# A change to a kernel

A Trainium2 kernel in Tile. Each change is traced through the code before it is run; then its result is given, and at the end why.

## The reference

~~~python
import numpy as np
import jax
import jax.numpy as jnp
def _softmax(x, axis=-1):
    return jax.nn.softmax(x, axis=axis)
def _gelu(x):
    return jax.nn.gelu(x, approximate=True)
def _silu(x):
    return jax.nn.silu(x)
def _sigmoid(x):
    return jax.nn.sigmoid(x)
def _layernorm(x, axis=-1, eps=1e-05):
    m = jnp.mean(x, axis=axis, keepdims=True)
    v = jnp.var(x, axis=axis, keepdims=True)
    return (x - m) / jnp.sqrt(v + eps)
def _scatter_add(tgt, idx, src, axis=0):
    return tgt.at[idx].add(src)
def _segment_sum(src, seg, n):
    return jax.ops.segment_sum(src, seg, n)
kernel_name = 'mk_gnn_preln_d1_gnn_r8_49c34e'
def setup_inputs(seed: int=0):
    np.random.seed(seed)
    _w = jnp.asarray
    def _rec_inputs():
        import jax
        import jax.numpy as jnp
        _gk = jax.random.key(seed)
        x = -0.000202 + 1 * jax.random.normal(jax.random.fold_in(_gk, 1), (12500, 128), jnp.float32)
        _s = jax.random.randint(jax.random.fold_in(_gk, 2), (200000,), 0, 12500, jnp.int32)
        _d = jax.random.randint(jax.random.fold_in(_gk, 3), (200000,), 0, 12500, jnp.int32)
        _loop = jnp.arange(12500, dtype=jnp.int32)
        src = jnp.concatenate([_s, _d, _loop])
        dst = jnp.concatenate([_d, _s, _loop])
        _o = jnp.argsort(dst, stable=True)
        src = src[_o]
        dst = dst[_o]
        edge_attr_64 = 0.000155561 + 1.00019 * jax.random.normal(jax.random.fold_in(_gk, 11), (412500, 64), jnp.float32)
        return (x, src, dst, edge_attr_64)
    x, src, dst, edge_attr_64 = _rec_inputs()
    def _L0_gnn_setup():
        import jax, jax.numpy as jnp
        import numpy as np
        N_NODES, N_EDGES = (6250, 75000)
        NODE_DIM, EDGE_DIM = (128, 64)
        H, HD = (4, 32)
        key = jax.random.key(seed)
        k = jax.random.split(key, 6)
        node_features = jax.random.normal(k[0], (N_NODES, NODE_DIM), jnp.float32)
        edge_indices = jax.random.randint(k[1], (2, N_EDGES), 0, N_NODES, jnp.int32)
        edge_features = jax.random.normal(k[2], (N_EDGES, EDGE_DIM), jnp.float32)
        W_node = jax.random.normal(k[3], (H * HD, NODE_DIM), jnp.float32) / np.sqrt(NODE_DIM).astype(np.float32)
        W_edge = jax.random.normal(k[4], (H * HD, EDGE_DIM), jnp.float32) / np.sqrt(EDGE_DIM).astype(np.float32)
        a = jax.random.normal(k[5], (H, 3 * HD), jnp.float32)
        return {'node_features': node_features, 'edge_indices': edge_indices, 'edge_features': edge_features, 'W_node': W_node, 'W_edge': W_edge, 'a': a}
    _L0_gnn_all = _L0_gnn_setup()
    _L0_gnn_in = {k: v for k, v in _L0_gnn_all.items() if k in ('W_node', 'W_edge', 'a')}
    del _L0_gnn_all
    return {'x': x, 'src': src, 'dst': dst, 'edge_attr_64': edge_attr_64, 'L0_gnn_W_node': _L0_gnn_in['W_node'], 'L0_gnn_W_edge': _L0_gnn_in['W_edge'], 'L0_gnn_a': _L0_gnn_in['a']}
def reference(x, src, dst, edge_attr_64, L0_gnn_W_node, L0_gnn_W_edge, L0_gnn_a):
    import jax
    import jax.numpy as jnp
    def _L0_gnn_ref(node_features, edge_indices, edge_features, W_node, W_edge, a):
        import jax, jax.numpy as jnp
        import numpy as np
        N_NODES, N_EDGES = (6250, 75000)
        NODE_DIM, EDGE_DIM = (128, 64)
        H, HD = (4, 32)
        num_nodes = node_features.shape[0]
        num_edges = edge_indices.shape[1]
        h = (node_features @ W_node.T).reshape(num_nodes, H, HD)
        e = (edge_features @ W_edge.T).reshape(num_edges, H, HD)
        src, tgt = (edge_indices[0], edge_indices[1])
        h_src = h[src]
        h_tgt = h[tgt]
        att_in = jnp.concatenate([h_src, h_tgt, e], axis=-1)
        att = jnp.sum(att_in * a, axis=-1)
        att = jnp.where(att > 0, att, 0.2 * att)
        m = jnp.maximum(jax.ops.segment_max(att, tgt, num_segments=num_nodes), 0.0)
        ex = jnp.exp(att - m[tgt])
        ones = jnp.ones((num_edges,), node_features.dtype)
        deg = jax.ops.segment_sum(ones, tgt, num_segments=num_nodes)
        denom = jax.ops.segment_sum(ex, tgt, num_segments=num_nodes) + (num_edges - deg)[:, None] * jnp.exp(-m)
        w = ex / denom[tgt]
        h_prime = jax.ops.segment_sum(w[:, :, None] * h_src, tgt, num_segments=num_nodes)
        return h_prime.reshape(num_nodes, H * HD)
    edge_index = jnp.stack([src, dst])
    h = jnp.maximum(_layernorm(x, axis=-1), 0.0)
    x = x + _L0_gnn_ref(h, edge_index, edge_attr_64, L0_gnn_W_node, L0_gnn_W_edge, L0_gnn_a)
    return x
_drawn_inputs = setup_inputs
def setup_inputs(seed=0):
    import zlib
    import numpy as np
    out = dict(_drawn_inputs(seed))
    spreads = {}
    factors = {}
    for name, (base, spread) in spreads.items():
        noise = np.random.default_rng([zlib.crc32(name.encode()), seed]).standard_normal(out[name].shape)
        drawn = base * np.exp(spread * noise) if base else spread * noise
        out[name] = jnp.asarray(drawn.astype(out[name].dtype))
    for name, factor in factors.items():
        out[name] = (out[name] * factor).astype(out[name].dtype)
    return out
~~~

## The kernel

This version passes the check below. Parts that the changes do not touch are left out, as marked.

~~~python
from contextlib import ExitStack
import concourse.bass as bass
import concourse.tile as tile
from concourse import mybir
from concourse.bass import ds
from concourse.masks import make_identity
from concourse._compat import with_exitstack
F32 = mybir.dt.float32
BF16 = mybir.dt.bfloat16
I32 = mybir.dt.int32
U8 = mybir.dt.uint8
AF = mybir.ActivationFunctionType
OP = mybir.AluOpType
AX = mybir.AxisListType
ENG = mybir.EngineType
P = 128
N = 12500
D = 128
E = 412500
K = 64
H = 4
HD = D // H
T = 7
CE = T * P
CT = 2 * T
NCH = -(-E // CE)
LAST = -(-(E - (NCH - 1) * CE) // P)
SB = 4
CB = 2 * SB - 1
NBT = -(-NCH // CB)
# ... lines 31 to 35 left out
MC = MB * CB
W = 32
RING = 4
AHEAD = 4
EARLY = 4
NB = -(-N // P)
NQ = NB * (P // W)
# ... lines 43 to 49 stand in the diff
AW = HD + 3
HB = HD + 1
EROW = H * AW
ROW = EROW + H
RUN = 256
BUF = max(CE, MC * 2 * AW, CB * H * AW)
BANKS = 2
BIG = 2.0**100
ROWSEMS = 8
# ... lines 59 to 65 left out
SPAN = NEXT * ROW + HALFROW
BLOCK = W * 2 * SPAN + ROW
def tiles_of(c):
    return 0 if c >= NCH else T if c < NCH - 1 else LAST
# ... lines 70 to 73 left out
def merges():
    pairs = [(b, b + MB - 1) for b in range(0, NBT - ALONE, MB)]
    return pairs + [(b, b) for b in range(len(pairs) * MB, NBT)]
def merge_of(b):
    return next((i, j) for i, j in merges() if i <= b <= j)
def chunks_of(first, last):
    return chunk_of(last + 1) - chunk_of(first)
def base_of(b):
    return sum(4 * n for _, n, behind in parts() if behind < b)
def parts():
    got, b0 = [], 0
    for n in [GB] * (NB // GB - 1) + [GB - GB // 2, GB // 2]:
        last = (b0 + n) * P + 2 * W
        b = next((b for _, b in merges() if chunk_of(b + 1) * CE * N >= last * E), NBT - 1)
        got.append((b0, n, b if b0 + n < NB else NBT - 1))
        b0 += n
# ... lines 90 to 95 left out
def kernel_body(
    ctx: ExitStack,
    tc: tile.TileContext,
    x: bass.AP,
    ends: bass.AP,
    dstc: bass.AP,
    ef: bass.AP,
    w_node: bass.AP,
    w_edge: bass.AP,
    a_col: bass.AP,
    out: bass.AP,
):
    nc = tc.nc
    NG = -(-NC2 // P)
    const = ctx.enter_context(tc.tile_pool(name="const", bufs=1))
    dram = ctx.enter_context(tc.tile_pool(name="dram", bufs=1, space=bass.MemoryType.DRAM))
    padded = dram.tile([NB * P + 1, ROW], F32, name="table")
    table = padded[:NB * P, :]
    near = dram.tile([NB * P, H], F32, name="near")
# ... lines 115 to 117 left out
    ident = const.tile([P, P], F32, name="ident")
    make_identity(nc, ident)
    rsame = const.tile([P, W], F32, name="rsame")
    tsel = const.tile([P, P // W], F32, name="tsel")
    riota = const.tile([P, W], F32, name="riota")
    nc.gpsimd.iota(riota, pattern=[[1, W]], base=0, channel_multiplier=0,
                   allow_small_or_imprecise_dtypes=True)
    eps = const.tile([P, 1], F32, name="eps")
    nc.gpsimd.memset(eps, EPS)
    rcol = const.tile([P, 1], F32, name="rcol")
    pid_c = const.tile([P, 1], I32, name="pid_c")
# ... lines 129 to 138 stand in the diff
    new = const.tile([P, NC2], F32, name="new")
    shared = const.tile([P, NC2], I32, name="shared")
    q0 = shared[0:1, :]
    q_rel = shared[W:W + 1, :]
    least_b = const.tile([1, NBT, CB + 1], I32, name="least_b")
    wa3 = const.tile([P, SB, R], F32, name="wa3")
    ext = const.tile([P, NG, 2], F32, name="ext")
# ... lines 146 to 164 left out
    row_sems = [tc.alloc_semaphore(f"rows{k}") for k in range(ROWSEMS)]
    row_done = [0] * ROWSEMS
    indices = ctx.enter_context(tc.tile_pool(name="indices", bufs=AHEAD))
    opening = ctx.enter_context(tc.tile_pool(name="ring0", bufs=1))
    second = ctx.enter_context(tc.tile_pool(name="ring1", bufs=1))
    def index(b):
        t = indices.tile([P, CB, 2, T], I32, name="ends")
        nc.sync.dma_start(t.rearrange("p q w t -> p (q w t)"), ends[:, chunk_of(b) * 2 * T:(chunk_of(b) + CB) * 2 * T])
        return t
    with (
        tc.manual_schedule(),
        tc.tile_pool(name="prep3", bufs=2) as p3,
        tc.tile_pool(name="prep1", bufs=1) as p1,
        tc.tile_pool(name="prep2", bufs=2) as p2,
        tc.tile_pool(name="prep_ps1", bufs=1, space=bass.MemoryType.PSUM) as pp1,
# ... lines 180 to 191 stand in the diff
        for s in range(2):
            nc.scalar.dma_start(we[:, s, :], w_edge)
        ac = p1.tile([P, 3], F32, name="ac")
        nc.scalar.dma_start(ac, a_col)
        first = p1.tile([P, 1], F32, name="first")
        nc.scalar.activation(first, eps, AF.Sqrt)
        pid = p1.tile([P, 1], I32, name="pid")
# ... lines 199 to 209 left out
        nc.vector.memset(wall, 0.0)
        nc.vector.memset(fresh, 1)
        tn = p1.tile([P, NB, H], F32, name="tn")
        loaded = []
        def load_extents():
            for g in range(NG):
                n = min(P, NC2 - g * P)
                dch = p3.tile([P, XB, D], F32, name="xg", bufs=5).rearrange("p b d -> p (b d)")[:, :CE].bitcast(I32)
                nc.sync.dma_start(dch[:n, :], dstc[g * P:g * P + n, :])
                loaded.append(dch)
        def lines():
            t = p3.tile([P, XB, D], F32, name="xg", bufs=5).rearrange("p b d -> p (b d)")
            return t[:, :NC2], t[:, NC2:2 * NC2]
        def extent(g):
            n = min(P, NC2 - g * P)
            dch = loaded[g]
            pen = p3.tile([P, XB, ROW], F32, name="rows").rearrange("p b d -> p (b d)")[:, :CE + 1]
            rise = p3.tile([P, XB, D], F32, name="xg", bufs=5).rearrange("p b d -> p (b d)")[:, :CE - 1].bitcast(I32)
            nc.vector.memset(pen[:, ::CE], -BIG)
            nc.vector.tensor_tensor(rise[:n, :], dch[:n, 1:], dch[:n, :CE - 1], op=OP.subtract)
            nc.vector.tensor_scalar(pen[:n, 1:CE], rise[:n, :], 0.0, -BIG, op0=OP.not_equal, op1=OP.mult)
            nc.sync.dma_start(pens[g * P:g * P + n, :], pen[:n, :])
            nc.vector.tensor_reduce(ext[:n, g, 0:1], dch[:n, :], AX.X, OP.min)
            nc.vector.tensor_reduce(ext[:n, g, 1:2], rise[:n, :], AX.X, OP.min)
        class Rows:
            pass
        sizes = [XS, 2 * XS] + [XB] * ((NB - 3 * XS) // XB)
# ... lines 237 to 255 stand in the diff
                u = Rows()
                u.s, u.i0, u.m = s, i0, min(XS, n - i0)
                s.units.append(u)
            return s
        def measure(u):
            s = u.s
            for i in range(u.i0, u.i0 + u.m):
                nc.vector.bn_stats(s.stats[:, i, :, :].rearrange("p a b -> p (a b)"), s.x[:, i, :])
            if u is not s.units[-1]:
                return
            n = s.n
            tot = p2.tile([P, XB, 2], F32, name="tot", bufs=5)
            nc.vector.tensor_tensor(tot[:, :n, :], s.stats[:, :n, 0, 1:], s.stats[:, :n, 1, 1:], op=OP.add)
            dif = p2.tile([P, XB], F32, name="dif", bufs=5)
            nc.vector.tensor_tensor(dif[:, :n], s.stats[:, :n, 0, 1], s.stats[:, :n, 1, 1], op=OP.subtract)
            nc.vector.scalar_tensor_tensor(dif[:, :n], dif[:, :n], D / 4.0, dif[:, :n], op0=OP.mult, op1=OP.mult)
            nc.vector.tensor_tensor(dif[:, :n], dif[:, :n], tot[:, :n, 1], op=OP.add)
            s.mean2, s.var = tot[:, :n, 0], dif[:, :n]
            measured.append(s)
        def root(s):
            n = s.n
            s.rstd = p2.tile([P, XB], F32, name="rstd", bufs=5)
            nc.scalar.activation(s.rstd[:, :n], s.var, AF.Sqrt, bias=eps, scale=1.0 / D)
            rooted.append(s)
        def deviate(s):
            n = s.n
            nc.vector.reciprocal(s.rstd[:, :n], s.rstd[:, :n])
            s.shift = p2.tile([P, XB], F32, name="shift", bufs=5)
            nc.vector.scalar_tensor_tensor(s.shift[:, :n], s.mean2, -0.5, s.rstd[:, :n], op0=OP.mult, op1=OP.mult)
        def normalize(u):
            s = u.s
            u.hn = p2.tile([P, XS, D], F32, name="hn", bufs=3)
            for i in range(u.m):
                k = slice(u.i0 + i, u.i0 + i + 1)
                if i == XS - 1 and u.i0 < 2 * XS:
                    nc.vector.tensor_scalar(u.hn[:, i, :], s.x[:, k, :].rearrange("p b d -> p (b d)"),
                                            s.rstd[:, k], s.shift[:, k], op0=OP.mult, op1=OP.add)
                else:
                    nc.scalar.activation(u.hn[:, i, :], s.x[:, k, :].rearrange("p b d -> p (b d)"), AF.Identity,
                                         scale=s.rstd[:, k], bias=s.shift[:, k])
        def turn(u):
            pt = pps.tile([P, XS, P], F32, name="pt")
            for i in range(u.m):
                nc.tensor.transpose(pt[:, i, :], u.hn[:, i, :], ident)
            u.pt = pt
        def keep_turned(u):
            u.hT = p2.tile([P, XS, P], F32, name="hT", bufs=3)
            nc.vector.tensor_scalar(u.hT[:, :u.m, :], u.pt[:, :u.m, :], 0.0, None, op0=OP.max)
        def project(u):
            u.ph = pps.tile([P, XS, ROW], F32, name="ph")
            for i in range(u.m):
# ... lines 307 to 318 stand in the diff
            nc.vector.tensor_copy(tn[:, s.b0:s.b0 + s.n, :], s.rows[:, :s.n, EROW:])
        def keep_near():
            pn = pp1.tile([NB, H, P], F32, name="pn")
            for h in range(H):
                nc.tensor.transpose(pn[:, h, :], tn[:, :, h], ident)
# ... lines 324 to 331 stand in the diff
            if len(groups) < len(sizes):
                s = load_rows(starts[len(groups)], sizes[len(groups)])
                groups.append(s)
                units.extend(s.units)
        for _ in range(5):
            load_next()
        ahead = 8
        for u in units[:ahead - 2]:
# ... lines 340 to 349 left out
        pw = pp1.tile([P, D], F32, name="pw")
        nc.tensor.transpose(pw, wn, ident)
        wall_h = wall[:, :EROW].rearrange("p (h k) -> p h k", h=H)
        nc.vector.tensor_copy(wall_h[:, :, :HD], pw.rearrange("p (h d) -> p h d", h=H))
# ... lines 354 to 356 left out
        nc.vector.tensor_copy(wall[:, EROW:], pa[:, H:])
# ... lines 358 to 364 left out
        def chunk_ranges():
# ... lines 366 to 370 left out
            for k in range(2):
                for g in range(NG):
                    n = min(P, NC2 - g * P)
                    nc.tensor.matmul(pb[k][:, g * P:g * P + n], ext[:n, g, k:k + 1].to_broadcast([n, P]),
                                     ident[:n, :n], start=True, stop=True)
# ... lines 376 to 387 left out
            nc.vector.tensor_scalar(least_b[:, :, :CB], bi[0:1, :NBT * CB].rearrange("o (b c) -> o b c", c=CB),
# ... lines 389 to 396 left out
            later, last = lines()
            nc.vector.tensor_scalar(bl, bi, W - 1, None, op0=OP.bitwise_and)
            nc.vector.tensor_copy(last, bl)
            nc.vector.tensor_scalar(later, last, rcol, None, op0=OP.is_gt)
            yield
            nc.vector.tensor_tensor(qn, qn, later, op=OP.add)
            nc.vector.memset(new[:, 0:1], -BIG)
            nc.vector.tensor_tensor(new[:, 1:], qn[:, 1:], qn[:, :NC2 - 1], op=OP.not_equal)
            nc.vector.memset(last, 1.0)
            nc.vector.tensor_copy(last[:, :NCH - 1], new[:, 1:NCH])
            yield
            nc.vector.tensor_scalar(new[:, 1:], new[:, 1:], -BIG, None, op0=OP.mult)
# ... lines 409 to 415 stand in the diff
        while k < len(units):
            for s in rooted:
                deviate(s)
            rooted.clear()
            if 0 <= k:
                project(units[k])
            if k + 2 < len(units):
                normalize(units[k + 2])
            for s in measured:
                root(s)
            measured.clear()
            if full:
                write(full)
            if k + 2 < len(units):
                turn(units[k + 2])
                u = units[k + 2]
                if u is u.s.units[-1]:
                    load_next()
            full = keep_rows(units[k]) if 0 <= k else None
            for _ in range(1 if k < whole - 4 else 3):
                if done < min(k + ahead + 1, len(units)) and (done < whole or k >= whole - 4):
                    measure(units[done])
                    done += 1
            if k + 2 < len(units):
                keep_turned(units[k + 2])
            if k == whole - 4:
                load_extents()
                early += [index(b) for b in range(2, AHEAD)]
            if k == whole:
                keep_near()
            if k >= whole:
                for _ in range(2):
                    next(ranges, None)
            k += 1
        for _ in ranges:
            pass
    stack = ctx.enter_context(ExitStack())
    work = stack.enter_context(tc.tile_pool(name="work", bufs=1))
    rings = [opening, second] + [stack.enter_context(tc.tile_pool(name=f"ring{k}", bufs=1)) for k in range(2, RING)]
    ps = stack.enter_context(tc.tile_pool(name="ps", bufs=1, space=bass.MemoryType.PSUM))
    bank = ps.tile([P, T * R + W + GB * 4 + MC * 2 + (LEVELS - 1) * T * CB], F32, name="exr")
# ... lines 457 to 461 left out
    z_ps = ps.tile([2 * R, CE], F32, name="z")
    sums_ps = ps.tile([P, 4 * RUN], F32, name="pa")
    wide_ps = sums_ps.rearrange("p (g c) -> p g c", g=2)[:, :, :SPAN]
    more_ps = ps.tile([P, 512], F32, name="more")
# ... lines 466 to 470 left out
    nc.scalar.copy(rows_ps, riota)
# ... lines 472 to 477 left out
    def load(s):
        c0 = s.c0
        s.eft = work.tile([P, SB, CE], F32, name="eft")
        nc.sync.dma_start(s.eft, ef[c0 * K:c0 * K + SB * P, :].rearrange("(j p) e -> p j e", p=P))
    def load_near(s):
        _, at = nc.values_load_multi_w_load_instructions(
            least_b[0:1, s.b, :s.chunks], engines=[ENG.SP], min_val=0, max_val=(NB * P - W) * NODE,
            skip_runtime_bounds_check_because="a dst is at most N, and N + W at most NB * P")
        for i, v in enumerate(at):
# ... lines 487 to 490 left out
    def spread(s):
        landed(nc.scalar, f"near{s.b}", near_sems, near_done, s.b % 2, lw[:, :, :])
        n = W * H // 2
        s.pick = pick
        if s.b == NBT - 1:
            s.pick = rings[NBT % RING].tile([P, T * CB, ROW], F32, name="hs").rearrange("p i c -> p (i c)")[
                :, :T * CB * n].rearrange("p (t q k) -> p t q k", t=T, q=CB)
        nc.scalar.copy(s.pick[:, :, :s.chunks, :], lw[:, None, :s.chunks, :n].to_broadcast([P, T, s.chunks, n]))
    def choose(s):
        nc.vector.tensor_tensor(
            away.rearrange("p (q t) -> p q t", t=T), s.ends[:, :, 1, :],
            floor[:, s.c0:s.c0 + CB, None].to_broadcast([P, CB, T]), op=OP.subtract)
# ... lines 503 to 505 left out
        for k in range(LEVELS):
            n = W * H >> (k + 1)
            bit = (bits_ps[:, k, :] if k < LEVELS - 1 else odd).rearrange("p (q t) -> p t q", t=T)[:, :, :s.chunks]
            if k:
                more = s.pick[:, :, :s.chunks, n:2 * n]
            else:
                more = lw[:, None, :s.chunks, n:].to_broadcast([P, T, s.chunks, n])
            nc.vector.copy_predicated(s.pick[:, :, :s.chunks, :n], bit[:, :, :, None].to_broadcast([P, T, s.chunks, n]), more)
# ... lines 514 to 527 stand in the diff
            hold = nc.gpsimd.memset(gate, 0.0)
            tc.add_manual_dep(hold.ins, behind.ins.name,
                              mybir.DependencyInfo(mybir.DependencyClass.Sync, mybir.DependencyReason.DATA))
        for t, q in s.tiles:
            n = rows_of(s.c0 + q, t)
            load = nc.gpsimd.indirect_dma_start(
                out=s.hs[:n, t * CB + q, :], out_offset=None, in_=table[:, :],
                in_offset=bass.IndirectOffsetOnAxis(ap=s.ends[:n, q, 0, t:t + 1], axis=0))
            if s.b == NBT - 1 and t >= EARLY:
                by_itself(load, "late", late_sems, late_done, 0)
            else:
                by_itself(load, f"rows{s.b}", row_sems, row_done, s.b % ROWSEMS)
# ... lines 540 to 544 left out
    def landed(engine, group, sems, done, k, *what):
        wait = engine.wait_ge(sems[k], done[k], synchronizes=[engine.lower_ap(w) for w in what])
        tc.declare_no_dep(wait.ins, group=group, reason="the semaphore counts these loads")
        tc.declare_fence(wait.ins, group=group)
    def load_pen(s):
        s.pen = pen_sb
        rows = pens[s.c0:s.c0 + CB, :]
        nc.sync.dma_start(s.pen[:CB * H, :], rows[:, None, :].to_broadcast([CB, H, CE + 1]))
# ... lines 553 to 555 left out
    def on_half(s, step):
        tc.declare_no_dep(step.ins, group=f"z{s.b + 1}", reason="the next batch has the other 32 partitions")
        tc.add_manual_dep(step.ins, s.made.ins.name, mybir.DependencyInfo(mybir.DependencyClass.Sync, mybir.DependencyReason.DATA))
    def begin(s):
        s.z = z_ps[s.b % 2 * R:(s.b % 2 + 1) * R, :]
        for part in (slice(0, HALF), slice(HALF, CE)):
# ... lines 562 to 565 left out
    def mark(s):
        s.hot = hot
        if s.b == NBT - 1:
# ... lines 569 to 571 left out
        dst = s.ends[:, :, 1, :]
        nc.vector.tensor_scalar(dk.rearrange("p (q t) -> p q t", t=T), dst, W - 1, None, op0=OP.bitwise_and)
        key = work.tile([P, CB * T], F32, name="key")
        nc.vector.tensor_scalar(key, away, float(W), float(W), op0=OP.is_ge, op1=OP.mult)
        nc.vector.tensor_tensor(key, key, dk, op=OP.add)
        for q0 in range(0, s.chunks, 2):
            n = min(2, s.chunks - q0)
            k = key[:, q0 * T:(q0 + n) * T].rearrange("p (q t) -> p q t", t=T)
            nc.vector.tensor_tensor(s.hot[:, :, q0:q0 + n, :].rearrange("p t q r -> p q t r"),
# ... lines 581 to 590 stand in the diff
        s.zst = work.tile([P, T, R], F32, name="zst")
        s.att = work.tile([P, BUF], F32, name="a")[:R, :CE]
        s.up = ps.tile([P, BANKS * 512], F32, name="up")[:R, :CE]
        s.m = work.tile([P, BUF], F32, name="m")[:R, :CE]
        s.both = work.tile([P, 2, T, R], F32, name="both")
    def weigh_part(s, t0, t1, before):
        zst, att, up, m, both = s.zst, s.att, s.up, s.m, s.both
        own = s.hs[:, :, :EROW].rearrange("p (t q) (h k) -> p t q h k", t=T, h=H)[:, t0:t1, :s.chunks, :, AW - 1]
# ... lines 599 to 605 left out
        for g in range(NQT):
            on_half(s, nc.vector.tensor_tensor(grouped(up, g), grouped(s.z, g),
                                               zst[g * R:(g + 1) * R, t0:t1, :], op=OP.add))
        z = s.z[:, e0:e1]
        nc.vector.tensor_scalar(att[:, e0:e1], up[:, e0:e1], 0.2, None, op0=OP.mult)
        on_half(s, nc.vector.tensor_tensor(z, up[:, e0:e1], att[:, e0:e1], op=OP.max))
        on_half(s, nc.vector.tensor_tensor_scan(up[:, e0:e1], s.pen[:, e0:e1], z, 0.0, op0=OP.add, op1=OP.max))
        mp = m[:, e0:e1]
        nc.vector.tensor_tensor_scan(mp[:, ::-1], s.pen[:, e1:e0:-1], up[:, e0:e1][:, ::-1], 0.0, op0=OP.add, op1=OP.max)
        on_half(s, nc.vector.tensor_tensor(att[:, e0:e1], z, mp, op=OP.subtract))
        for g in range(NQT):
            nc.scalar.activation(both[g * R:(g + 1) * R, 0, t0:t1, :], grouped(att, g), AF.Exp)
        if before:
            collect(before)
        for g in range(NQT):
            nc.vector.scalar_tensor_tensor(both[g * R:(g + 1) * R, 1, t0:t1, :], grouped(s.pen[:, 1:], g), -1.0 / BIG,
                                           grouped(up, g), op0=OP.mult, op1=OP.mult)
        nc.vector.transpose(ex_ps[:, t0:t1, :].rearrange("p t r -> p (t r)"),
                            both[:, 0, t0:t1, :].rearrange("p t r -> p (t r)"))
        nc.vector.transpose(zst[:, t0:t1, :].rearrange("p t r -> p (t r)"),
                            both[:, 1, t0:t1, :].rearrange("p t r -> p (t r)"))
        nc.vector.tensor_copy(own, zst[:, t0:t1, :s.chunks * H].rearrange("p t (q h) -> p t q h", h=H))
    def end_in_parts(s):
        nc.vector.memset(s.pen[:, EARLY * P:EARLY * P + 1], -BIG)
        spans = ((0, EARLY), (EARLY, T))
# ... lines 631 to 634 left out
        nc.vector.tensor_copy(breaks[:, :, 0], new[:, s.c0:s.c0 + s.chunks])
        sums = []
        def keep(i):
            nc.scalar.copy(r[:, :, 1 + i::len(spans)], sums[i])
        for i, (t0, t1) in enumerate(spans):
            if i:
                landed(nc.vector, "late", late_sems, late_done, 0, s.hs[:, EARLY * CB:, :], s.ends[:, :, :, :])
# ... lines 642 to 648 left out
            held = [min(tiles_of(s.c0 + q), t1) for q in range(s.chunks)]
# ... lines 650 to 658 left out
    def multiply(s, q, t0, t1):
        rows = s.hs[:, :, :EROW].rearrange("p (t q) (h k) -> p q t h k", q=CB, h=H)[:, q, t0:t1, :, :HB]
        nc.vector.tensor_tensor(
            rows, rows, ex_ps[:, t0:t1, q * H:(q + 1) * H, None].to_broadcast([P, t1 - t0, H, HB]), op=OP.mult)
    def add_up(s, pa, q, t0, t1):
        for t in range(t0, t1):
            for h in range(H):
                scattered[s.b] = nc.tensor.matmul(
                    pa[h * W:(h + 1) * W, q * AW:(q + 1) * AW], s.hot[:, t, q, :],
                    s.hs[:, t * CB + q, h * AW:(h + 1) * AW],
                    start=(t == t0), stop=(t == t1 - 1), tile_position=(0, h * W))
    def scatter(s):
        ex = ex_ps[:, :, :CB * H].rearrange("p t (q h) -> p t q h", h=H)
        flat = s.hs.rearrange("p i c -> p (i c)")
        for t in range(T):
            rows = s.hs[:, t * CB:(t + 1) * CB, :EROW].rearrange("p q (h k) -> p q h k", h=H)[:, :, :, :HB]
            nc.vector.tensor_tensor(rows, rows, ex[:, t, :, :, None].to_broadcast([P, CB, H, HB]), op=OP.mult)
            for g in range(2):
                at = (t * CB + g * NEXT) * ROW + g * HALFROW
# ... lines 678 to 680 left out
    def pass_on(s):
        stage = work.tile([P, 2, SPAN], F32, name="stage")
        nc.scalar.copy(stage, wide_ps)
        nc.scalar.dma_start(wide[:P * 2 * SPAN].rearrange("(p k) -> p k", p=P), stage.rearrange("p g c -> p (g c)"))
    def turn_sums(s):
        turned = work.tile([P, CB, AW], F32, name="turned")
        s.sums = turned.rearrange("p q d -> p d q")
        blocks = wide.rearrange("(q m) -> q m", q=SB)[:, :W * 2 * SPAN].rearrange("q (i k) -> i q k", i=W)
        for h in range(H):
            cut = SB if h < H // 2 else NEXT
            for g, q in ((0, slice(0, cut)), (1, slice(cut, CB))):
                at = g * (SPAN - HALFROW) + h * AW
                nc.scalar.dma_start(turned[h * W:(h + 1) * W, q, :],
                                    blocks[:, q.start - g * NEXT:q.stop - g * NEXT, at:at + AW])
    merged, scattered = {}, {}
    def collect(s):
        first, last = merge_of(s.b)
        if s.b == first:
            n = chunks_of(first, last)
            r = work.tile([P, AW * (MC + 1)], F32, name="r")
            merged[first] = r[:, :AW * (n + 1)].rearrange("p (d c) -> p d c", d=AW),
        at = 1 + s.c0 - chunk_of(first)
        nc.scalar.copy(merged[first][0][:, :, at:at + CB], s.sums)
# ... lines 704 to 714 left out
    def columns(c, k):
        _, got = nc.values_load_multi_w_load_instructions(
# ... lines 717 to 719 left out
    def merge(c0, count, r, breaks=None):
# ... lines 721 to 725 left out
        up = ps.tile([P, BANKS * 512], F32, name="up")
# ... lines 727 to 737 left out
        dif = work.tile([P, 2, MC], F32, name="dif")
# ... lines 739 to 742 left out
        scale = up[:, 512:512 + MC]
        nc.scalar.activation(scale[:, :n], dif[:, 1, :n], AF.Exp)
        nc.scalar.activation(f[:, :HD + 1, 1:n + 1], dif[:, 0, None, :n].to_broadcast([P, HD + 1, n]), AF.Exp)
        nc.vector.tensor_copy(r[:, :AW - 1, 0], carry)
        here = here_ps[:, :count, :]
        nc.vector.tensor_copy(here, lastm[:, c0:c0 + count, :])
        got = columns(c0, min(CB, count))
        part = r[:, :HD + 1, 1:n + 1]
        nc.vector.tensor_tensor(part, part, scale[:, None, :n].to_broadcast([P, HD + 1, n]), op=OP.mult)
        val = work.tile([P, CE], F32, name="up")[:, :flat].rearrange("p (d c) -> p d c", d=AW - 1)
# ... lines 753 to 757 left out
        put = up[:, :MC * 2 * AW].rearrange("p (c j d) -> p c j d", c=MC, j=2)
# ... lines 759 to 763 left out
        for i0 in range(0, count, CB):
            if i0:
                got = columns(c0 + i0, min(CB, count - i0))
            for i, v in enumerate(got):
                sums = acc[:, ds(v, 2), :]
                nc.vector.tensor_tensor(sums, sums, put[:, i0 + i, :, :], op=OP.add)
    def load_chunks(g):
        n = min(P, NC2 - g * P)
        dch = work.tile([P, CE], I32, name="up")
# ... lines 773 to 778 left out
    def count_windows():
        far = work.tile([P, NG], I32, name="far")
        nc.vector.tensor_tensor(far, ext[:, :, 1], ext[:, :, 0], op=OP.subtract)
        nc.vector.tensor_scalar(far, far, 5, None, op0=OP.arith_shift_right)
        more = work.tile([P, NG], F32, name="more")
        nc.vector.tensor_copy(more, far)
        row = more_ps[:1, :NC2]
        for g in range(NG):
            n = min(P, NC2 - g * P)
            nc.tensor.matmul(row[:, g * P:g * P + n], more[:n, g:g + 1], ident[:n, :n], start=True, stop=True)
        return row
    def add_windows(row):
        both = work.tile([1, NC2], F32, name="both")
        nc.vector.tensor_tensor(both, row, bad, op=OP.add)
        late_f = work.tile([1, 1], F32, name="late_f")
        nc.vector.tensor_reduce(late_f, both, AX.X, OP.add)
        nc.vector.tensor_copy(both, row)
        by_step = both.rearrange("p (s c) -> p s c", c=2)
# ... lines 797 to 800 left out
        need = work.tile([P, CE], F32, name="up")[0:1, :NC2]
        nc.vector.memset(need, 0.0)
        for b0, n, b in parts():
            c = chunk_of(b + 1)
            if c < NCH:
                nc.vector.memset(need[:, c:c + 1], float((b0 + n) * (P // W)))
        nc.vector.tensor_tensor(both, q0, need, op=OP.is_lt)
        more_f = work.tile([1, 1], F32, name="more_f")
        nc.vector.tensor_reduce(more_f, both, AX.X, OP.add)
        nc.vector.tensor_tensor(late_f, late_f, more_f, op=OP.add)
        nc.vector.memset(need, float(NQ))
        for b in range(NBT):
            if b == NBT - 1 or base_of(b + 1) > base_of(b):
                c = chunk_of(b + 1) - 1
                nc.vector.memset(need[:, c:c + 1], float(base_of(b) + WQ - 2))
        nc.vector.tensor_tensor(both[:, :NCH], q0[:, :NCH], need[:, :NCH], op=OP.is_gt)
        nc.vector.tensor_reduce(more_f, both[:, :NCH], AX.X, OP.add)
# ... lines 818 to 821 left out
    def by_head(what, b0, n, h):
        return what[b0 * P:b0 * P + n * W, h * HD:(h + 1) * HD].rearrange("(q i) d -> i q d", i=W)
    def of_part(b0, n):
        return min(4 * n, (N - b0 * P) // W), max(0, min(4 * n * W, N - b0 * P) % W)
    def load_part(pool, b0, n, xg=None):
        full, left = of_part(b0, n)
        if xg is None:
            xg = pool.tile([P, GB * 4, HD], F32, name="xg")
        if full < 4 * n:
            nc.vector.memset(xg[:, full:4 * n, :], 0.0)
        for h in range(H):
            nc.sync.dma_start(xg[h * W:(h + 1) * W, :full, :], by_head(x, b0, full, h))
            if left:
                nc.sync.dma_start(xg[h * W:h * W + left, full, :], x[N - left:N, h * HD:(h + 1) * HD])
        return xg
    def finish(pool, em, b0, n, sums):
        full, left = of_part(b0, n)
        xg = held_x.pop(b0, None)
        if xg is None:
            xg = load_part(pool, b0, n)
        em = em[:, :n * 4]
        nc.scalar.activation(em, sums[:, :, AW - 1], AF.Exp, scale=-1.0)
        rest = pool.tile([P, GB * 4], F32, name="rest")[:, :n * 4]
        nc.vector.tensor_scalar(rest, sums[:, :, HD + 1], -1.0, float(E), op0=OP.mult, op1=OP.add)
        nc.vector.tensor_tensor(em, em, rest, op=OP.mult)
        nc.vector.tensor_tensor(em, em, sums[:, :, HD], op=OP.add)
        nc.vector.reciprocal(em, em)
        wgt = pool.tile([P, BUF], F32, name="a")[:, :GB * 4 * HD].rearrange("p (q d) -> p q d", d=HD)
        nc.vector.tensor_tensor(wgt[:, :n * 4, :], sums[:, :, :HD], em[:, :, None].to_broadcast([P, n * 4, HD]),
                                op=OP.mult)
        part = xg[:, :n * 4, :]
        nc.vector.tensor_tensor(part, part, wgt[:, :n * 4, :], op=OP.add)
        def store():
            for h in range(H):
                engine = nc.scalar if h % 2 else nc.sync
                engine.dma_start(by_head(out, b0, full, h), xg[h * W:(h + 1) * W, :full, :])
# ... lines 858 to 910 stand in the diff
            s = batches[b] = Batch()
            s.b = b
            s.hs = None
            s.c0 = chunk_of(b)
            s.chunks = chunk_of(b + 1) - s.c0
        return batches[b]
    stores = []
    def close(s):
        first, last = merge_of(s.b)
        if s.b != last:
            return
        merge(chunk_of(first), chunks_of(first, last), *merged.pop(first))
        for b0, n, behind in parts():
            if behind == last:
                at = 4 * b0 - base_of(last)
                stores.append(finish(work, em_ps, b0, n, acc[:, at:at + 4 * n, :]))
        if last < NBT - 1 and base_of(last + 1) > base_of(last):
            shift_sums((base_of(last + 1) - base_of(last)) // 4, base_of(last + 1) // 4)
# ... lines 929 to 948 stand in the diff
            before = batches[b - 1] if 1 <= b <= NBT - ALONE else None
            soon = b >= NBT - ALONE
            if AHEAD <= b + 3 < NBT:
                batch(b + 3).ends = index(b + 3)
            load_near(batch(b + 1))
            if before and merge_of(b - 1)[1] == b - 1:
                for b0, n, behind in parts():
                    if behind == b - 1 and not held_x:
                        held_x[b0] = load_part(work, b0, n)
            if b:
                gather(batch(b + 1), scattered.get(b + 1 - RING))
            if b + 2 < NBT:
                load(batch(b + 2))
            if b + 2 < NBT:
                open_rows(batch(b + 2))
            if b == NBT - 2:
                spread(batch(b + 1))
                choose(batch(b + 1))
                mark(batch(b + 1))
            weigh(s, before)
            load_pen(batch(b + 1))
            if b < NBT - 2:
                mark(s)
            for store in stores:
                store()
# ... lines 974 to 981 stand in the diff
            if before:
                close(before)
            dch = load_chunks(b - 2) if 0 <= b - 2 < NG else None
            if b < NBT - 2:
                choose(batch(b + 1))
            if dch is not None:
                highest(b - 2, dch)
            if b == NBT - 3:
                mark(batch(b + 1))
            if b + 2 < NBT:
                begin(batch(b + 2))
            if b == 2 + NG:
                add_windows(count_windows())
            if b == 1:
                nc.scalar.copy(acc.rearrange("p q d -> p (q d)"), carry_m.to_broadcast([P, WQ * AW]))
                near_columns()
            if soon:
                for b0, n, behind in parts():
                    if behind == b and not held_x:
                        held_x[b0] = load_part(work, b0, n)
                collect(s)
                close(s)
            if b + 2 < NBT:
                clear_rows(batch(b + 2))
        s = batch(NBT - 1)
# ... lines 1007 to 1009 left out
        kept = rings[(NBT - 2) % RING].tile([P, T * CB, ROW], F32, name="hs").rearrange("p i c -> p (i c)")[
            :, :GB * D].rearrange("p (q d) -> p q d", d=HD)
        for b0, n, behind in parts():
            if behind == s.b:
                held_x[b0] = load_part(work, b0, n, kept)
# ... lines 1015 to 1018 left out
    work = stack.enter_context(tc.tile_pool(name="rest", bufs=1))
    ps = stack.enter_context(tc.tile_pool(name="rest_ps", bufs=1, space=bass.MemoryType.PSUM))
    everything = work.tile([P, NQ * AW], F32, name="everything")
    full = everything.rearrange("p (q d) -> p q d", d=AW)
    def window():
# ... lines 1024 to 1032 left out
        tn = work.tile([P, NB, H], F32, name="tn")
        nc.sync.dma_start(tn, table[:, EROW:].rearrange("(b p) h -> p b h", p=P))
        tq = work.tile([P, NQ], F32, name="tq")
        for s in range(P // W):
            ptn = ps.tile([P, NB], F32, name="pz")
            for h in range(H):
                nc.tensor.matmul(ptn[h * W:(h + 1) * W, :], ident[s * W:(s + 1) * W, s * W:(s + 1) * W],
# ... lines 1040 to 1053 left out
        lows = ps.tile([P, 512], F32, name="pz")[:1, :NC2]
        for g in range(NG):
            n = min(P, NC2 - g * P)
            nc.tensor.matmul(lows[:, g * P:g * P + n], ext[:n, g, 0:1], ident[:n, :n], start=True, stop=True)
        base = work.tile([1, NC2], F32, name="base")
        nc.vector.tensor_scalar(base, lows, -float(W), None, op0=OP.add)
        rows = [base.rearrange("p (s c) -> p s c", c=2)[:, :, c] for c in range(2)]
        for i, row in enumerate([left_row] + rows):
            nc.vector.tensor_tensor(hit, sel, row, op=OP.mult)
            nc.vector.tensor_reduce(got[:, i:i + 1], hit, AX.X, OP.add)
        nc.vector.tensor_tensor(left_row, left_row, sel, op=OP.subtract)
# ... lines 1065 to 1082 left out
        by_step = ends.rearrange("p (s c w t) -> p s c w t", c=2, w=2, t=T)
# ... lines 1084 to 1088 left out
        hs = work.tile([P, CT, ROW], F32, name="hs")
        for t in range(CT):
            nc.gpsimd.indirect_dma_start(
                out=hs[:, t, :], out_offset=None, in_=table[:, :],
                in_offset=bass.IndirectOffsetOnAxis(ap=src_w[:, t:t + 1], axis=0))
        hs4 = hs[:, :, :EROW].rearrange("p t (h k) -> p t h k", h=H)
        pst = ps.tile([P, 2], F32, name="pz")
# ... lines 1096 to 1123 left out
        nc.scalar.activation(pen, hot, AF.Identity, scale=BIG, bias=neg_big)
# ... lines 1125 to 1138 left out
        pt = ps.tile([P, 4, P], F32, name="pt")
# ... lines 1140 to 1191 left out
        t2 = ps.tile([P, 2, AW], F32, name="pt")
# ... lines 1193 to 1213 left out
        rest = work.tile([1, 1], F32, name="left")
        nc.vector.tensor_reduce(rest, left_row, AX.X, OP.max)
        done = work.tile([1, 1], I32, name="done")
        nc.vector.tensor_scalar(done, rest, 0.0, None, op0=OP.is_le)
# ... lines 1218 to 1231 left out
def kernel(x, src, dst, edge_attr_64, L0_gnn_W_node, L0_gnn_W_edge, L0_gnn_a):
# ... lines 1233 to 1235 left out
    def padded(v, fill):
        full = np.full((NC2 * CE,) + v.shape[1:], fill, v.dtype)
# ... lines 1238 to 1261 left out
~~~

## The check

Each version is built for the chip and then run in the instruction-level simulator with its race detector on. The run must end, and the outputs must be finite and agree with the reference within bounds. A version can fail by a data race, a semaphore race, a deadlock, NaN or inf, wrong values, a read of memory that it has not written, or a refusal by the build. The simulator fills memory that was never written with NaN and refuses most reads of bytes that still belong to an earlier tile. Tile gives a tile its slot at its first write; tiles of one tag take their slots in the order in which the code first writes them, while other ready work may be reordered; a deadlock over slots is found when the kernel is built.

## Change 1, to the kernel above

~~~diff
--- before.py
+++ after.py
@@ -43,7 +43,6 @@
 GB = 7
 XB = 9
 LOOSE = 1
-RAW = (T * CB, 2 * XB)
 XS = 3
 R = 2 * SB * H
 NQT = P // R
@@ -129,10 +128,6 @@
     nc.gpsimd.iota(pid_c, pattern=[[0, 1]], base=0, channel_multiplier=1)
     floor = const.tile([P, NC2], F32, name="floor")
     acc = const.tile([P, WQ, AW], F32, name="acc")
-    spared = [0]
-    def spare(n):
-        spared[0] += n
-        return acc.rearrange("p q d -> p (q d)")[:, spared[0] - n:spared[0]]
     wall = const.tile([P, ROW], F32, name="wall")
     fresh = const.tile([P, 1], I32, name="fresh")
     lastm = const.tile([P, NC2, 2], U8, name="lastm")
@@ -180,12 +175,6 @@
         tc.tile_pool(name="prep_ps", bufs=2, space=bass.MemoryType.PSUM) as pps,
     ):
         early = [index(b) for b in range(2)]
-        raw = [opening.tile([P, T * CB, ROW], F32, name="hs"), second.tile([P, T * CB, ROW], F32, name="hs")]
-        for k, n in enumerate(RAW):
-            for i in range(n):
-                nc.gpsimd.indirect_dma_start(
-                    out=raw[k][:, i, :D], out_offset=None, in_=x[:, :],
-                    in_offset=bass.IndirectOffsetOnAxis(ap=early[k][:, i % CB, 0, i // CB:i // CB + 1], axis=0))
         wn = p1.tile([P, D], F32, name="wn")
         nc.scalar.dma_start(wn, w_node)
         we = p1.tile([P, 2, K], F32, name="we")
@@ -237,19 +226,15 @@
         sizes += [2 * XS, NB - sum(sizes) - 2 * XS]
         def load_rows(b0, n):
             s = Rows()
-            s.b0, s.n, s.raw = b0, n, b0 >= NB
-            if s.raw:
-                s.rows = raw[0][:, b0 - NB:b0 - NB + n, :]
-                s.x = s.rows[:, :, :D]
-            else:
-                full = min(n, (N - b0 * P) // P)
-                s.x = p3.tile([P, XB, D], F32, name="xg", bufs=5)
-                nc.sync.dma_start(s.x[:, :full, :],
-                                  x[b0 * P:(b0 + full) * P, :].rearrange("(b p) d -> p b d", p=P))
-                if full < n:
-                    nc.vector.memset(s.x[:, full, :], 0.0)
-                    rest = N - (b0 + full) * P
-                    nc.sync.dma_start(s.x[:rest, full, :], x[(b0 + full) * P:N, :])
+            s.b0, s.n = b0, n
+            full = min(n, (N - b0 * P) // P)
+            s.x = p3.tile([P, XB, D], F32, name="xg", bufs=5)
+            nc.sync.dma_start(s.x[:, :full, :],
+                              x[b0 * P:(b0 + full) * P, :].rearrange("(b p) d -> p b d", p=P))
+            if full < n:
+                nc.vector.memset(s.x[:, full, :], 0.0)
+                rest = N - (b0 + full) * P
+                nc.sync.dma_start(s.x[:rest, full, :], x[(b0 + full) * P:N, :])
             s.stats = p2.tile([P, XB, 2, 3], F32, name="stats", bufs=5)
             s.units = []
             for i0 in range(0, n, XS):
@@ -307,12 +292,12 @@
                 nc.tensor.matmul(u.ph[:, i, :], u.hT[:, i, :], wall, start=True, stop=True)
         def keep_rows(u):
             s = u.s
-            if u is s.units[0] and not s.raw:
+            if u is s.units[0]:
                 s.rows = p3.tile([P, XB, ROW], F32, name="rows")
             rows = s.rows[:, u.i0:u.i0 + u.m, :]
             nc.scalar.copy(rows, u.ph[:, :u.m, :])
             nc.vector.memset(rows[:, :, :EROW].rearrange("p b (h k) -> p b h k", h=H)[:, :, :, HD:HD + 2], 1.0)
-            return s if u is s.units[-1] and not s.raw else None
+            return s if u is s.units[-1] else None
         def write(s):
             nc.scalar.dma_start(table[s.b0 * P:(s.b0 + s.n) * P, :].rearrange("(b p) c -> p b c", p=P),
                                 s.rows[:, :s.n, :])
@@ -324,8 +309,6 @@
             turned = p1.tile([NB, P, H], F32, name="turned")
             nc.scalar.copy(turned.rearrange("b p h -> b h p"), pn)
             nc.sync.dma_start(near.rearrange("(b p) h -> b (p h)", p=P), turned.rearrange("b p h -> b (p h)"))
-        tables = len(sizes)
-        sizes += [min(XB, RAW[0] - i) for i in range(0, RAW[0], XB)]
         starts = [sum(sizes[:i]) for i in range(len(sizes))]
         groups, units, measured, rooted = [], [], [], []
         def load_next():
@@ -409,7 +392,7 @@
             nc.vector.tensor_tensor(lastm[:, :, 1], last, later, op=OP.mult)
             nc.vector.tensor_tensor(lastm[:, :, 0], last, lastm[:, :, 1], op=OP.subtract)
         ranges = chunk_ranges()
-        whole = sum(-(-n // XS) for n in sizes[:tables])
+        whole = sum(-(-n // XS) for n in sizes)
         done = ahead - 2
         full = None
         k = -2
@@ -514,14 +497,14 @@
     def open_rows(s):
         if s.hs is not None:
             return
-        s.hs = raw[s.b] if s.b < 2 else rings[s.b % RING].tile([P, T * CB, ROW], F32, name="hs")
+        s.hs = rings[s.b % RING].tile([P, T * CB, ROW], F32, name="hs")
     def clear_rows(s):
         s.tiles = []
         for t in range(T):
             for q in range(s.chunks):
                 if t >= tiles_of(s.c0 + q) or rows_of(s.c0 + q, t) < P:
                     nc.vector.memset(s.hs[:, t * CB + q, :], 0.0)
-                if t < tiles_of(s.c0 + q) and t * CB + q >= (RAW[s.b] if s.b < 2 else 0):
+                if t < tiles_of(s.c0 + q):
                     s.tiles.append((t, q))
     def gather(s, behind=None):
         if behind is not None:
@@ -581,10 +564,9 @@
                                     rows_ps[:, None, None, :].to_broadcast([P, n, T, W]),
                                     k[:, :, :, None].to_broadcast([P, n, T, W]), op=OP.is_equal)
     def weigh(s, before):
-        if s.b:
-            last = EARLY * CB if s.b == NBT - 1 else T * CB
-            landed(nc.vector, f"rows{s.b}", row_sems, row_done, s.b % ROWSEMS,
-                   s.hs[:, RAW[1] if s.b == 1 else 0:last, :], *([s.ends[:, :, :, :]] if s.b < NBT - 1 else []))
+        last = EARLY * CB if s.b == NBT - 1 else T * CB
+        landed(nc.vector, f"rows{s.b}", row_sems, row_done, s.b % ROWSEMS,
+               s.hs[:, :last, :], *([s.ends[:, :, :, :]] if s.b < NBT - 1 else []))
         open_weights(s)
         weigh_part(s, 0, EARLY if s.b == NBT - 1 else T, before)
     def open_weights(s):
@@ -858,53 +840,6 @@
                 if left:
                     engine.dma_start(out[N - left:N, h * HD:(h + 1) * HD], xg[h * W:h * W + left, full, :])
         return store
-    def measure_late(s):
-        n = RAW[1]
-        s.x = s.hs[:, :n, :D]
-        stats = spare(n * 6).rearrange("p (i a b) -> p i a b", i=n, a=2)
-        for i in range(n):
-            nc.vector.bn_stats(stats[:, i, :, :].rearrange("p a b -> p (a b)"), s.x[:, i, :])
-        tot = spare(n * 2).rearrange("p (i a) -> p i a", a=2)
-        nc.vector.tensor_tensor(tot, stats[:, :, 0, 1:], stats[:, :, 1, 1:], op=OP.add)
-        dif = spare(n)
-        nc.vector.tensor_tensor(dif, stats[:, :, 0, 1], stats[:, :, 1, 1], op=OP.subtract)
-        nc.vector.scalar_tensor_tensor(dif, dif, D / 4.0, dif, op0=OP.mult, op1=OP.mult)
-        nc.vector.tensor_tensor(dif, dif, tot[:, :, 1], op=OP.add)
-        s.rstd = spare(n)
-        nc.scalar.activation(s.rstd, dif, AF.Sqrt, bias=eps, scale=1.0 / D)
-        s.mean2 = tot[:, :, 0]
-    def rows_late(s):
-        n = RAW[1]
-        nc.vector.reciprocal(s.rstd, s.rstd)
-        shift = spare(n)
-        nc.vector.scalar_tensor_tensor(shift, s.mean2, -0.5, s.rstd, op0=OP.mult, op1=OP.mult)
-        both = ps.tile([P, BANKS * 512], F32, name="up")
-        more = more_ps
-        turned = {}
-        rooms = [(spare(XS * D), spare(XS * P)) for _ in range(2)]
-        for u in range(n // XS + 1):
-            if u * XS < n:
-                hn = rooms[u % 2][0].rearrange("p (i d) -> p i d", d=D)
-                for i in range(XS):
-                    k = slice(u * XS + i, u * XS + i + 1)
-                    if i == XS - 1:
-                        nc.vector.tensor_scalar(hn[:, i, :], s.x[:, k, :].rearrange("p b d -> p (b d)"),
-                                                s.rstd[:, k], shift[:, k], op0=OP.mult, op1=OP.add)
-                    else:
-                        nc.scalar.activation(hn[:, i, :], s.x[:, k, :].rearrange("p b d -> p (b d)"), AF.Identity,
-                                             scale=s.rstd[:, k], bias=shift[:, k])
-                pt = (more if u % 2 else both)[:, :XS * P]
-                for i in range(XS):
-                    nc.tensor.transpose(pt[:, i * P:(i + 1) * P], hn[:, i, :], ident)
-                turned[u] = rooms[u % 2][1]
-                nc.vector.tensor_scalar(turned[u], pt, 0.0, None, op0=OP.max)
-            if u:
-                ph = both[:, 512:512 + XS * ROW].rearrange("p (i c) -> p i c", c=ROW)
-                for i in range(XS):
-                    nc.tensor.matmul(ph[:, i, :], turned[u - 1][:, i * P:(i + 1) * P], wall, start=True, stop=True)
-                rows = s.hs[:, (u - 1) * XS:u * XS, :]
-                nc.scalar.copy(rows, ph)
-                nc.vector.memset(rows[:, :, :EROW].rearrange("p b (h k) -> p b h k", h=H)[:, :, :, HD:HD + 2], 1.0)
     batches = {}
     def batch(b):
         if b not in batches:
@@ -929,20 +864,19 @@
     with tc.manual_schedule():
         for k in range(AHEAD):
             batch(k).ends = early[k]
+        for k in range(3):
+            open_rows(batch(k))
+        for k in range(2):
+            clear_rows(batch(k))
+            gather(batch(k))
         load_near(batch(0))
-        batch(0).hs = raw[0]
         load_pen(batch(0))
         load(batch(0))
-        open_rows(batch(2))
-        open_rows(batch(1))
-        clear_rows(batch(1))
-        gather(batch(1))
         begin(batch(0))
         load(batch(1))
         spread(batch(0))
         choose(batch(0))
         begin(batch(1))
-        measure_late(batch(1))
         for b in range(NBT - 1):
             s = batch(b)
             batches.pop(b - 2, None)
@@ -974,8 +908,6 @@
             stores.clear()
             scatter(s)
             pass_on(s)
-            if b == 0:
-                rows_late(batch(1))
             if b < NBT - 2:
                 spread(batch(b + 1))
             turn_sums(s)
~~~

### Trace

1. The hunks, in order.
 - `RAW` is removed, and so is `spare`, which lent out `acc`.
 - Prep loses the two `raw` tiles (tag `hs` in `opening` and `second`) and their indirect loads from `x`.
 - `load_rows` loses its raw branch, and every group now takes an `xg` slot.
 - `keep_rows` loses the raw tests and always takes `rows`.
 - `sizes` no longer grows by the raw groups. `tables` is gone, and `whole` sums all of `sizes`.
 - `open_rows`, `clear_rows` and `weigh` lose their cases for b < 2, so batch 0 also waits on `row_sems[0]`.
 - `measure_late` and `rows_late` are removed, with their calls and their use of `up`, `more_ps` and `acc`.
 - The start now opens `hs` for batches 0 to 2, and clears and gathers batches 0 and 1 from `table`.

2. Numbers. NB = ceil(12500/128) = 98 and NCH = ceil(412500/896) = 461. CB = 7 and T = 7, so a full batch has 49 tiles. NBT = ceil(461/7) = 66.

3. Semaphore of batch 0. Is the new wait in `weigh` met only by its own loads? `gather(batch(0))` sends 49 loads, 784 counts at 16 each, to `row_sems[0]`. The next user is batch 8, gathered at b = 7 with `behind` = `scattered.get(4)`. That scatter comes after batch 4's wait on the vector queue, which comes after batch 0's wait there. No increment of batch 8 can reach the wait of batch 0. Batch 1 has 49 loads instead of 31 on `row_sems[1]`, and its next user is batch 9, held behind batch 5. This closes.

4. Index tiles. Could `index(4)`, issued at b = 1, overwrite `early[0]` while a gather still reads it? The wait of batch 0 now names `s.ends[:, :, :, :]` for every b < NBT - 1 and `s.hs[:, :49, :]`. It stands in b = 0, before the load. This closes.

5. Row buffers. Do batches 0 and 1 have bytes before `weigh` reads them? Chunks 0 to 13 have seven tiles each, and their 49 `(t, q)` pairs all enter `s.tiles`. The gathers therefore cover all of `hs`. At b = 0, `if b:` skips the gather of batch 1, which is already issued, and b = 1 gathers batch 2 after its `clear_rows` at the end of b = 0. No batch is gathered twice or missed.

6. `acc`. Did anything depend on the borrowed bytes? The removed functions were the borrowers. At b = 1 `nc.scalar.copy(acc..., carry_m...)` fills all WQ * AW columns. `up` gets its tile in `open_weights`. Nothing printed needs the removed writes, and the change adds no space.

7. Prep sizes. The list starts [3, 6]. (98 - 9) // 9 = 9 groups of nine bring the sum to 90. Then 6 and 98 - 90 - 6 = 2 are added. That is 13 groups with units 1 + 2 + 27 + 2 + 1 = 33, so `whole` = 33. Before the change six raw groups followed (9, 9, 9, 9, 9, 4) with 3 * 5 + 2 = 17 more units. `len(units)` was then 50 while `whole` was also 33. Now `len(units)` ends at 33, equal to `whole`.

8. The pipelined loop `while k < len(units):`, which is not changed. First trip, k = -2: it normalizes and turns unit 0. Middle trip, k = 10: it projects unit 10, normalizes unit 12, writes a group if one was finished at k = 9, and keeps the rows of unit 10. At k = 29 = `whole - 4`, `load_extents()` and the early indices still run. Last trip, k = 32: it projects and keeps unit 32, then k becomes 33 and 33 < 33 ends the loop.

9. Does anything in the loop need a trip at k = 33? Two things do. The first is `if k == whole: keep_near()`. This needs k = 33 inside the body, and no such trip exists. The printed code after the loop is only `for _ in ranges: pass`. `keep_near` holds the printed write of `near`: `nc.sync.dma_start(near.rearrange(...), turned...)`. It is never issued.

10. The second is the last table write. `full = keep_rows(units[k])` runs after `if full: write(full)` in a trip, so each group is written one trip late. Unit 32 closes the last group (b0 = 96, n = 2) at k = 32. Its `write` would be at k = 33, so it is never issued. Table rows 96 * 128 = 12288 to 12543 are never written, and nodes 12288 to 12499 are real nodes. Before the change the raw units made the trip k = 33 and hid both dependences.

11. Do the ranges also fail? `next(ranges, None)` under `k >= whole` never runs, but the final `for _ in ranges` drains the generator. `extent` may be called in left-out lines. As far as printed, this closes.

12. Who reads `near`? `load_near(batch(0))` loads positions from `least_b` with `max_val=(NB * P - W) * NODE` on SP, and `spread` waits on `near_sems` for `lw`, the window of target terms. The copying DMA itself is in left-out lines 487 to 490. By name, by bound and by the shape W * H, the source is `near`. With `keep_near` gone, that DRAM tile has no printed writer at all and gets no slot from a first write. Its read at batch 0 is of memory never written.

13. Who reads the missing table rows? `gather(batch(0))` and `gather(batch(1))` read `table[:, :]` through sources drawn over 0 to 12499. About 1.7 percent of them fall in 12288 to 12499, and each batch has 6272 edges. Around a hundred edges per batch would fetch unwritten rows, which the simulator holds as NaN. They feed the scores and the sums, and so the output.

14. Weighing. The new start and its semaphores hold. The failure is in the prep pipeline, where two actions at k = `whole` have lost their trip. Both are certain on every schedule. `near` without any writer is the more basic fault, since its tile never gets its first write. The unwritten table rows are also reads of memory never written. If both reads are let through, NaN follows. The forecast is a refused read of never-written memory, with NaN as the nearest alternative.

Verdict before the run: it reads memory that it has not written, or goes out of bounds (chance of passing: 3 in 100).

### Result

The version produced NaN or inf.

~~~text
NonfiniteError: table_60 has 288 nan elements, 1.5625% of the runs that the gather moves
~~~

## Trying a fix

Steps 9 and 10 found it. `ROW` is 144, so the message's 288 elements are two unwritten `table` rows, and 2/128 is its 1.5625%. The repair must supply the last `write(full)`, then `keep_near()`; after the loop nothing depends on a trip.

~~~diff
--- before.py
+++ after.py
@@ -425,10 +425,7 @@
                 load_extents()
                 early += [index(b) for b in range(2, AHEAD)]
-            if k == whole:
-                keep_near()
-            if k >= whole:
-                for _ in range(2):
-                    next(ranges, None)
             k += 1
+        write(full)
+        keep_near()
         for _ in ranges:
             pass
~~~

At the loop's end `full` holds the group of two blocks, so `write` stores its rows and fills the last columns of `tn`. `keep_near` then turns a complete `tn`, and the generator is drained afterwards, in the old order, so tiles of one tag keep their order. No tile or space is added beyond what the kernel before the change had. The remaining risk is a fault further on that the NaN hid, in the first wait of batch 0 or in left-out code. A pass is likely. Chance of passing: 85 in 100.

The patched version passed the check.

In the printed code `write(full)` gives the last rows of `table` their writer and `keep_near()` gives `near` its writer, and the run with both calls passed; the patched version was not run on a chip. It cures the fault. The in-loop calls of `ranges` that it drops had no trip left, so no part of the change is given up. `write(full)` could also follow `keep_rows` in its own trip, with `keep_near()` after the loop; that form was not run. No run tested either call alone.

## Why change 1 failed

The deciding rule is that the bytes that a gather moves out of a table that the kernel itself fills need an issued writer. The rule and the NaN fill come from the check's text; that these bytes have no issued writer comes from the code. Before the change the trips of the raw units came after the last real unit and carried the late work. A chip would be harmed: the gather would fetch whatever DRAM held as node rows, and `near` would have no printed writer (not run).

The trace in hindsight. The cause was right, but the outcome was not: step 14 forecast "a refused read of never-written memory", while the run reported NaN elements that a gather moves out of `table`; step 14 had named NaN as the nearest alternative. Steps 9 and 10 decided it, and their counts hold on recount. Step 14 put `near` first as "more basic"; the message names `table`, and `gather(batch(0))` is also written before `load_near(batch(0))`. Step 12 says that `near` "gets no slot from a first write"; the build nevertheless gave a program that ran, so that did not stop it. Step 12 leaned on the left-out lines of `load_near`, and step 11 on left-out calls of `extent`. No message showed the missing `keep_near()` by itself; the patched version calls it after the loop.

To carry over. When a change removes trailing items from a software-pipelined loop, check that the actions that run one trip late, or at `k == whole`, still have a trip. Then trace the readers of whatever those actions write.
